# A change to a kernel

A Trainium2 kernel in raw Bass. Each change is traced through the code before it is run; then its result is given, and at the end why.

## The inputs

From the reference program:

~~~python
kernel_name = 'mk_cond_resid_d2_seqx_r4_aac9f7'
~~~

The reference program's inputs, by name, type and shape:

~~~text
x: float32 [8, 512, 256]
cond_256: float32 [8, 64]
L0_cond_Wqkv: float32 [768, 256]
L0_cond_bqkv: float32 [768]
L0_cond_Wout: float32 [256, 256]
L0_cond_bout: float32 [256]
L0_cond_Wc1: float32 [256, 320]
L0_cond_bc1: float32 [256]
L0_cond_Wc2: float32 [16, 256]
L0_cond_bc2: float32 [16]
L0_cond_We1: float32 [256, 64]
L0_cond_be1: float32 [256]
L0_cond_We2: float32 [256, 256]
L0_cond_be2: float32 [256]
L0_cond_ln_g: float32 [256]
L0_cond_ln_b: float32 [256]
L1_cond_rms_w: float32 [256]
L1_cond_wg_W: float32 [256, 8]
L1_cond_wg_b: float32 [8]
L1_cond_gg_W: float32 [64, 8]
L1_cond_gg_b: float32 [8]
L1_cond_W1: float32 [8, 256, 512]
L1_cond_b1: float32 [8, 512]
L1_cond_W2: float32 [8, 512, 512]
L1_cond_b2: float32 [8, 512]
L1_cond_W3: float32 [8, 512, 256]
L1_cond_b3: float32 [8, 256]
~~~

## The kernel

This version passes the check below. Parts that the changes do not touch are left out, as marked.

~~~python
from contextlib import ExitStack
import numpy as np
import concourse.bass as bass
from concourse import mybir
P = 128
B, S, E = 8, 512, 256
H, HD = 16, 16
CD = 64
NX, M = 8, 512
T = B * S
ET = E // P
TT = S // P
G = 4
# ... lines 14 to 17 left out
Q_PARTS = (0, 0, 1)
K_PARTS = (0, 1, 0)
STACK = HD * len(Q_PARTS)
ROW_HALF = P // 2
SHIFT_UNIT = 32768.0
PSCALE = 8.0
# ... lines 24 to 29 left out
CAP = T + TS
ROW = E + 16
VW = E + HD
CW, DEST = E, E + NX
PADS = (S + TS) // P
WEIGHTS = (ET + M // P) * M + M // P * E
LAYERS = {"w1": (0, M), "w2": (ET * M, M), "w3": ((ET + M // P) * M, E)}
HALF = WEIGHTS // 2
QUARTER = WEIGHTS // 4
WSCALE = 16.0
# ... lines 40 to 42 left out
I32 = mybir.dt.int32
ALU = mybir.AluOpType
ACT = mybir.ActivationFunctionType
X = mybir.AxisListType.X
# ... lines 47 to 63 left out
def program(nc, dram, out):
    with ExitStack() as ctx:
        def sb(name, shape, dt=F32):
            return ctx.enter_context(nc.sbuf_tensor(name, shape, dt))
# ... lines 68 to 75 left out
        parts_dram = nc.dram_tensor("parts_dram", [2, 2 * E, S], F16).ap()
# ... lines 77 to 83 left out
def after(engine, semaphore, count):
    if not (isinstance(count, int) and count == 0):
        engine.wait_ge(semaphore, count)
SHIFTS_AT = {14: (0, 1), 2: (1, 0), 6: (2, 0), 10: (3, 0)}
PLAN = {
    0: [("coh", 0, 0)],
    1: [("ot", 3, -1), ("v", 0, 1)],
    2: [("at", 1, -1), ("v", 1, 1)],
    3: [("v", 2, 1), ("op", 0, -1)],
# ... lines 93 to 113 stand in the diff
        return []
    i, ahead = SHIFTS_AT[s % SLOTS]
    b = s // SLOTS + ahead
    return [("mt", i, b)] if 0 <= b < B else []
def tasks(s):
    early = [(what, 0, 0) for what in SETUP_PLAN.get(s, [])]
    here = [(what, i, s // SLOTS + ahead) for what, i, ahead in PLAN[s % SLOTS]]
    return early + [t for t in here if 0 <= t[2] < B]
# ... lines 122 to 131 left out
def attention(nc, dram, banks, w, start, region, expert, first_row, raw, raw_in, xs, parts_dram, out):
    with ExitStack() as own:
        def sb(name, shape, dt=F32):
            return own.enter_context(nc.sbuf_tensor(name, shape, dt))
        def sem(name):
            return own.enter_context(nc.semaphore(name))
        wox, bvx = sb("wox", [P, ET, E + NX]), sb("bvx", [P, VW])
        w = dict(w, wo=wox[:, :, 0:E], bv=bvx[:, 0:E])
        w.update({n: sb("w_" + n, INPUTS[n]) for n in FIRST_LOADS + SECOND_LOADS + THIRD_LOADS if n not in w})
        high = {n: sb(n + "_hi", [P, ET, VW if n == "wv" else E], F16) for n in SPLIT}
# ... lines 142 to 148 stand in the diff
        fp, sq, fpT = sb("fp", [B, E]), sb("sq", [B, E]), sb("fpT", [P, ET, B])
        lg, st = sb("lg", [B, S]), sb("st", [B, 8])
        fa = sb("fa", [P, TT, B])
        ident = sb("ident16", [P, P], F16)
        ones, ones16, tri16 = sb("ones", [P, P]), sb("ones16", [P, P], F16), sb("tri16", [P, P], F16)
# ... lines 154 to 161 left out
        shift = sb("shift", [G, 2, S], F16)
# ... lines 163 to 165 left out
        z, ez = sb("z", [P, TT, H]), sb("ez", [P, TT, H])
        coh = sb("coh", [P, 2, TT, H])
        div, rdiv = sb("div", [P, TT, G]), sb("rdiv", [P, TT, G])
# ... lines 169 to 188 stand in the diff
        used, number = sb("used", [P, NO]), sb("number", [P, NO])
        owned = sb("owned", [P, NO, NX])
        x_in, xr_in = sem("x_in"), sem("xr_in")
        first_in, second_in, third_in, bias_in = sem("first_in"), sem("second_in"), sem("third_in"), sem("bias_in")
        w_high, w_low, wg_set, wgr_set, boc_set = sem("w_high"), sem("w_low"), sem("wg_set"), sem("wgr_set"), sem("boc_set")
        cleared, ones_set, bank_cleared, fields_set = sem("cleared"), sem("ones_set"), sem("bank_cleared"), sem("fields_set")
        max_set, field_exp, field_set = sem("max_set"), sem("field_exp"), sem("field_set")
        fp_set = sem("fp_set")
        x_hi, x_lo = sem("x_hi"), sem("x_lo")
        parts_high, parts_done = sem("parts_high"), sem("parts_done")
        parts_out, stack_in = sem("parts_out"), sem("stack_in")
        a_ready, a_read, b_ready, b_read = sem("a_ready"), sem("a_read"), sem("b_ready"), sem("b_read")
        mx_split, shift_in = sem("mx_split"), sem("shift_in")
        slots_free, out_copied = sem("slots_free"), sem("out_copied")
# ... lines 203 to 210 stand in the diff
        block = own.enter_context(nc.Block())
        def evicted(engine, t):
            side, no = USES[t]
            engine.wait_ge(misc_read[side], no + 1)
        @block.sync
        def _(sp):
            def load(names, done):
                for n in names:
                    sp.dma_start(w[n][tuple(slice(None) for _ in w[n].shape)], dram[n]).then_inc(done, 16)
            def load_x(b):
                sp.dma_start(xT[:, :, :], dram["xT"][:, :, b * S:(b + 1) * S]).then_inc(x_in, 16)
            def write_parts(b):
                sp.wait_ge(parts_done, 4 * b + 4)
# ... lines 224 to 239 stand in the diff
                    .then_inc(rows_kept, 16)
            def fill(end):
                sp.dma_start(xs[bass.ds(end, S + TS), :].rearrange("(p r) n -> p r n", r=PADS), pads[:, :, :])\
                    .then_inc(filled, 16)
            load_x(0)
            load(FIRST_LOADS, first_in)
            load(THIRD_LOADS, third_in)
# ... lines 247 to 254 stand in the diff
                        load_x(b + 3)
                    if 0 <= b - 1:
                        keep_rows(b - 1)
                    if 0 <= b < B:
                        sp.dma_start(xr[:, :, 0:E], dram["x"][:, b * TT:(b + 1) * TT, :]).then_inc(xr_in, 16)
                if at == 15 and 0 <= b + 2 < B:
                    write_parts(b + 2)
                if s == -1:
                    sp.wait_ge(fields_set, 1)
                    sp.dma_start(xs[NX * CAP:NX * CAP + TS, :].rearrange("(p r) n -> p r n", r=TS // P),
                                 pads[:, 0:TS // P, :]).then_inc(filled, 16)
                if s == 6 * SLOTS + 8:
                    for half in range(2):
                        sp.dma_start(raw[:, half, :], dram["we"][:, 0, half * HALF:(half + 1) * HALF]).then_inc(raw_in[half], 16)
                    for n in ("b1", "b2"):
                        sp.dma_start(w[n][:, :, :], dram[n]).then_inc(bias_in, 16)
                if s == (B - 1) * SLOTS + 12:
                    sp.wait_ge(ends_set, 1)
# ... lines 273 to 280 left out
        def _(pool):
# ... lines 282 to 292 left out
            def fade(i, b):
                evicted(pool, ("ot", 2 * i + 1, b))
                c = slice(i * E // 2, (i + 1) * E // 2)
                pool.wait_ge(fv_set, b + 1)
                nc.gpsimd.tensor_tensor(att[:, :, c], att[:, :, c], fv[:, :, c], ALU.add).then_inc(faded, 1)
            def field_values(b):
                evicted(pool, ("vs", 0, b))
                evicted(pool, ("fa", 0, 0))
# ... lines 301 to 315 stand in the diff
                    for t in range(TT):
                        pool.indirect_dma_start(out=xs, out_offset=bass.IndirectOffsetOnAxis(ap=slot[:, i, t:t + 1], axis=0),
                                                in_=rows[:, t, :], in_offset=None).then_inc(scattered, 16)
            nc.gpsimd.memset(ones[:, :], 1.0).then_inc(cleared, 1)
            nc.gpsimd.memset(v[:, :, :, 0:H, SUM:SUM + 1], 1.0).then_inc(cleared, 1)
# ... lines 321 to 326 stand in the diff
            nc.gpsimd.memset(pads[:, :, :], 0.0).then_inc(cleared, 1)
# ... lines 328 to 334 stand in the diff
            for s in range(FIRST, LAST):
                b, at = s // SLOTS, s % SLOTS
                if at == 1 and 0 <= b < B:
                    evicted(pool, ("coh", 0, b))
                    nc.gpsimd.tensor_scalar(z[:, :, :], z[:, :, :], -88.0, None, ALU.max).then_inc(z_ready, 1)
                if at == 2:
                    if 0 <= b - 1 < B:
                        fade(1, b - 1)
                    if 0 <= b < B:
# ... lines 344 to 361 stand in the diff
        def _(pe):
            def a_tile(s, n):
                h = s // TT % NG * G + head_of(n, True)
                at, par, no = s % TT, s // SLOTS % 2, s * G + n
                if no >= A_RING:
                    pe.wait_ge(a_read, no - A_RING + 1)
                if s % SLOTS == 0 and n == 0:
                    pe.wait_ge(stack_in, READS * (s // SLOTS + 1))
# ... lines 370 to 372 left out
            def b_tile(s, n):
                h = s // TT % NG * G + n
                at, par, no = s % TT, s // SLOTS % 2, s * G + n
                if no >= B_RING:
                    pe.wait_ge(b_read, no - B_RING + 1)
                if at == 0 and n == 0:
                    pe.wait_ge(shift_in, 32 * (s // TT + 1))
                r = slice(h % 2 * ROW_HALF, h % 2 * ROW_HALF + STACK + 1)
                nc.tensor.matmul(b_bank[no % B_RING][:, :], k[r, par, h // 2, at * P:(at + 1) * P], q[r, par, h // 2, :],
                                 start=True, stop=True).then_inc(b_ready, 1)
            def pv(s):
                g, jt, par = s // TT % NG, s % TT, s // SLOTS % 2
                pe.wait_ge(b_read, (s + 1) * G)
# ... lines 386 to 395 stand in the diff
                last.then_inc(slots_free, 1)
            def inputs_ready(t):
                what, i, b = t
                if what in ("pj", "c1", "v"):
# ... lines 400 to 406 stand in the diff
                elif what == "cond":
                    pe.wait_ge(second_in, 16 * len(SECOND_LOADS))
                elif what in ("wog", "gg"):
                    pe.wait_ge(boc_set, 2)
                    pe.wait_ge(wgr_set, 1)
                elif what == "fp":
                    evicted(pe, ("cond", 0, 0))
                elif what == "fpT":
                    pe.wait_ge(fp_set, 1)
                elif what == "field":
                    evicted(pe, ("fpT", 0, 0))
                    pe.wait_ge(third_in, 16 * len(THIRD_LOADS))
                elif what == "fa":
                    pe.wait_ge(field_set, 1)
                elif what == "coh":
                    evicted(pe, ("c1", 0, b))
# ... lines 423 to 433 stand in the diff
                    pe.wait_ge(faded, 2 * b + i + 1)
                elif what == "op":
                    evicted(pe, ("at", 0, b))
                    evicted(pe, ("at", 1, b))
                    evicted(pe, ("wog", 0, 0))
# ... lines 439 to 445 stand in the diff
                    done = nc.tensor.matmul(out_ap, a, c, start=(first and n == 0), stop=(last and n == 2),
                                            skip_group_check=True)
                return done
            def turned(m, src):
                for t in range(TT):
                    last = nc.tensor.transpose(m[:, t * P:(t + 1) * P], src(t), w["ident"][:, :])
                return last
            def product(t):
# ... lines 454 to 458 left out
                if what in ("pj", "c1"):
                    n = "wc1x" if what == "c1" else "wq" if i < ET else "wk"
                    f = slice(i % ET * P, (i % ET + 1) * P)
                    for e in range(ET):
                        last = thirds(m[:, :], high[n][:, e, f], low[n][:, e, f], x_high[:, b % 2, e, :], x_low[:, b % 2, e, :],
                                      e == 0, e == ET - 1, False)
                elif what == "v":
                    r = slice(i * P, (i + 1) * P)
                    for e in range(ET):
                        last = thirds(m[:, 0:VW], high["wv"][:, e, :], low["wv"][:, e, :], x_high[:, b % 2, e, r],
                                      x_low[:, b % 2, e, r], e == 0, e == ET - 1, True)
                elif what == "cond":
                    for f in range(ET):
                        nc.tensor.matmul(m[:, f * B:(f + 1) * B], w["we1"][:, f * P:(f + 1) * P], w["cT"][:, :],
                                         start=(f == 0), stop=True, skip_group_check=True)
                        last = nc.tensor.matmul(m[:, (ET + f) * B:(ET + f + 1) * B], w["wc1c"][:, f * P:(f + 1) * P],
                                                w["cT"][:, :], start=False, stop=True, skip_group_check=True)
                elif what == "wog":
# ... lines 477 to 480 left out
                    for e in range(ET):
                        last = nc.tensor.matmul(m[:, ET * NX:(ET + 1) * NX], bocr[:, e, :], wgr[:, e, :],
                                                start=False, stop=(e == ET - 1), skip_group_check=True)
                elif what == "gg":
                    for c in range(B):
                        last = nc.tensor.matmul(m[:, c * NX:(c + 1) * NX], crep[:, c, :], w["gg"][:, :],
                                                start=(c == 0), stop=True, skip_group_check=True)
                elif what == "fp":
                    for e in range(ET):
                        last = nc.tensor.matmul(m[0:B, 0:E], e1[:, e, :], w["we2"][:, e, :], start=(e == 0), stop=(e == ET - 1))
                elif what == "fpT":
                    for e in range(ET):
                        last = nc.tensor.transpose(m[:, e * B:(e + 1) * B], fp[:, e * P:(e + 1) * P], w["ident"][0:B, 0:B])
                elif what == "field":
                    for e in range(ET):
                        last = nc.tensor.matmul(m[0:B, :], fpT[:, e, :], w["pe"][:, e, :], start=(e == 0), stop=(e == ET - 1))
                elif what == "fa":
                    for t2 in range(TT):
                        last = nc.tensor.transpose(m[:, t2 * B:(t2 + 1) * B], lg[:, t2 * P:(t2 + 1) * P], w["ident"][0:B, 0:B])
                elif what == "coh":
                    for t2 in range(TT):
                        for e in range(ET):
                            last = nc.tensor.matmul(m[:, t2 * H:(t2 + 1) * H], hT[:, e, t2 * P:(t2 + 1) * P],
# ... lines 504 to 512 stand in the diff
                        last = nc.tensor.transpose(turned_shift[:, t2 * P:(t2 + 1) * P], mxp[:, i % 2, t2, :], ident[:, :])
                elif what == "ot":
                    last = turned(m, lambda t2: oT[:, t2 * P:(t2 + 1) * P])
                elif what == "at":
                    last = turned(m, lambda t2: att[:, t2, i * P:(i + 1) * P])
                elif what == "op":
                    for e in range(ET):
                        last = nc.tensor.matmul(m[:, 0:E + NX], attT[:, e, i * P:(i + 1) * P], wox[:, e, :],
                                                start=(e == 0), stop=(e == ET - 1))
                elif what == "count":
                    marks = both[:, :, :].rearrange("p t e -> p (t e)")
                    nc.tensor.matmul(m[:, 0:TT * NX], tri16[:, :], marks, start=True, stop=True, skip_group_check=True)
                    for t2 in range(1, TT + 1):
                        last = nc.tensor.matmul(m[:, t2 * NX:(TT + 1) * NX], ones16[:, :], marks[:, 0:(TT + 1 - t2) * NX],
                                                start=False, stop=(t2 == TT), skip_group_check=True)
                last.then_inc(misc_ready[side], 1)
# ... lines 529 to 544 left out
        def _(act):
            def ready(t):
                side, no = USES[t]
                act.wait_ge(misc_ready[side], no + 1)
                return misc[side], misc_read[side]
            def split_weights(n):
                act.wait_ge(*((first_in, 16 * len(FIRST_LOADS)) if n in FIRST_LOADS else (third_in, 16 * len(THIRD_LOADS))))
                nc.scalar.activation(high[n][:, :, 0:E], w[n][:, :, :], ACT.Copy, scale=PSCALE).then_inc(w_high, 1)
            def split_x(b):
# ... lines 554 to 557 left out
                nc.scalar.activation(x_high[:, b % 2, :, :], xT[:, :, :], ACT.Copy).then_inc(x_hi, 1)
            def take(t):
                what, i, b = t
                if what == "pj":
                    m, done = ready(t)
                    after(act, parts_done, 4 * b)
                    nc.scalar.activation(full[:, i, :], m[:, :], ACT.Identity, scale=1.0 / PSCALE,
                                         bias=w["bq" if i < ET else "bk"][:, i % ET:i % ET + 1]).then_inc(done, 1)
                elif what == "c1":
# ... lines 567 to 572 stand in the diff
                elif what == "cond":
                    m, done = ready(t)
                    for f in range(ET):
                        nc.scalar.activation(e1[:, f, :], m[:, f * B:(f + 1) * B], ACT.Relu, bias=w["be1"][:, f:f + 1])
                    for f in range(ET):
                        last = nc.scalar.activation(cbias[:, f, :], m[:, (ET + f) * B:(ET + f + 1) * B], ACT.Identity,
                                                    bias=w["bc1"][:, f:f + 1])
                    last.then_inc(done, 1)
                elif what == "field":
                    m, done = ready(t)
                    act.wait_ge(max_set, 1)
                    nc.scalar.activation(lg[:, :], m[0:B, :], ACT.Exp, bias=st[:, 5:6], accum_out=st[:, 6:7]).then_inc(done, 1)
            def copy_out(s):
                act.wait_ge(slots_free, s + 1)
                if s // TT > 0:
                    step = s // TT - 1
# ... lines 589 to 600 stand in the diff
                    if n == 0:
                        after(act, slots_free, max(s - TT + 1, 0))
                    act.wait_ge(b_ready, no + 1)
                    nc.scalar.activation(pr[:, s % TT, n, :], b_bank[no % B_RING][:, :], ACT.Exp, scale=SCALE).then_inc(b_read, 1)
            for n in SECOND_LOADS:
                act.dma_start(w[n][tuple(slice(None) for _ in w[n].shape)], dram[n]).then_inc(second_in, 16)
# ... lines 607 to 609 left out
            for s in range(FIRST, LAST):
                b, at = s // SLOTS, s % SLOTS
# ... lines 612 to 616 left out
                if at % TT == 0 and scored(s - 1):
                    copy_out(s - 1)
                if 4 <= at < 8 and 0 <= b - 1 < B:
# ... lines 620 to 632 stand in the diff
                    act.wait_ge(z_ready, b + 1)
                    nc.scalar.activation(ez[:, :, :], z[:, :, :], ACT.Exp, scale=-1.0).then_inc(ez_ready, 1)
                if at == 4 and 0 < b + 2 < B:
                    split_x(b + 2)
        @block.vector
        def _(dve):
            V = nc.vector
            n_link = [0]
            def chain(ins):
                n_link[0] += 1
                ins.then_inc(link, 1)
                dve.wait_ge(link, n_link[0])
            def reduce_head(s, n):
# ... lines 646 to 648 left out
                V.tensor_reduce(mx[:, g % 2, s % TT, c:c + 1], a_bank[no % A_RING][:, :], X, ALU.max).then_inc(a_read, 1)
            def split_maxima(g):
                dve.wait_ge(a_read, (g + 1) * TT * G)
                V.tensor_scalar(mxp[:, g % 2, :, :], mx[:, g % 2, :, :], -1.0 / SHIFT_UNIT, None, ALU.mult).then_inc(mx_split, 1)
            def newton(r, t, m):
                chain(V.tensor_tensor(t, r, r, ALU.mult))
                chain(V.scalar_tensor_tensor(t, t, -0.5, m, ALU.mult, ALU.mult))
                chain(V.scalar_tensor_tensor(r, t, 1.5, r, ALU.add, ALU.mult))
            def first_guess(r, t, m):
                chain(V.tensor_scalar(t.bitcast(I32), m.bitcast(I32), 1, None, ALU.arith_shift_right))
                chain(V.tensor_scalar(r.bitcast(I32), t.bitcast(I32), -1.0, float(0x5f3759df), ALU.mult, ALU.add))
            def take(t):
# ... lines 661 to 676 stand in the diff
                                          w["gate_b"][:, 0:1, :].to_broadcast([P, B, NX]), ALU.add))
                    V.tensor_tensor(gb, gb, w["gate_b"][:, 1:2, :].to_broadcast([P, B, NX]), ALU.add).then_inc(done, 1)
                    dve.wait_ge(done, no + 1)
                elif what == "fp":
                    chain(V.tensor_tensor(fp[:, :], m[0:B, 0:E], w["be2"][:, :], ALU.add))
                    chain(V.reduce_sum(st[:, 0:1], fp[:, :], axis=X))
                    V.tensor_scalar(st[:, 1:2], st[:, 0:1], 1.0 / E, None, ALU.mult).then_inc(done, 1)
                    dve.wait_ge(done, no + 1)
# ... lines 685 to 692 left out
                    V.tensor_tensor(fp[:, :], fp[:, :], w["ln_b"][:, :], ALU.add).then_inc(fp_set, 1)
# ... lines 694 to 713 left out
                elif what == "op":
# ... lines 715 to 717 left out
                    V.tensor_tensor(rows[:, i, 0:E + NX], m[:, 0:E + NX], xr[:, i, :], ALU.add).then_inc(done, 1)
                elif what == "count":
                    chain(V.tensor_tensor(row[:, :, :], start[:, None, :].to_broadcast([P, TT, NX]),
                                          m[:, 0:TT * NX].rearrange("p (t e) -> p t e", t=TT), ALU.add))
                    V.tensor_tensor(start[:, :], start[:, :], m[:, TT * NX:(TT + 1) * NX], ALU.add).then_inc(done, 1)
                    dve.wait_ge(done, no + 1)
                    if b == B - 2:
                        V.tensor_copy(iend[:, :], start[:, :]).then_inc(ends_set, 1)
                elif what == "ot":
                    dve.wait_ge(coh_set, b + 1)
                    o = m[:, :].rearrange("p (t h r) -> p t h r", t=TT, h=G)
                    chain(V.tensor_tensor(div[:, :, :], o[:, :, :, SUM], coh[:, b % 2, :, i * G:(i + 1) * G], ALU.mult))
                    chain(V.reciprocal(rdiv[:, :, :], div[:, :, :]))
                    V.tensor_tensor(att[:, :, i * G * HD:(i + 1) * G * HD].rearrange("p t (h d) -> p t h d", h=G),
                                    o[:, :, :, 0:HD], rdiv[:, :, :, None].to_broadcast([P, TT, G, HD]), ALU.mult)\
                        .then_inc(done, 1)
            def over_experts(a):
# ... lines 735 to 779 stand in the diff
                chain(V.tensor_scalar(icount[:, :], counted[:, :], float(TS - 1), None, ALU.add))
                chain(V.tensor_scalar(icount[:, :], icount[:, :], TS.bit_length() - 1, None, ALU.arith_shift_right))
                chain(V.tensor_copy(tiles[:, :], icount[:, :]))
                chain(V.tensor_scalar(tiles[:, :], tiles[:, :], 1.0, None, ALU.max))
                chain(V.tensor_copy(ends[:, :], tiles[:, :]))
                for e in range(1, NX):
                    chain(V.tensor_tensor(ends[:, e:e + 1], ends[:, e:e + 1], ends[:, e - 1:e], ALU.add))
# ... lines 787 to 793 left out
                chain(V.tensor_tensor(owned[:, :, :], w["count"][:, None, 0:NX].to_broadcast([P, NO, NX]),
                                      number[:, :, None].to_broadcast([P, NO, NX]), ALU.is_equal))
                chain(V.tensor_tensor(owned[:, :, :], owned[:, :, :], moved[:, None, :].to_broadcast([P, NO, NX]), ALU.mult))
                chain(V.reduce_sum(number[:, :], owned[:, :, :], axis=X))
                chain(V.tensor_scalar(used[:, :], w["count"][:, :], ends[:, NX - 1:NX], None, ALU.is_lt))
                chain(V.scalar_tensor_tensor(number[:, :], w["count"][:, :], float(TS), number[:, :], ALU.mult, ALU.subtract))
# ... lines 800 to 812 left out
            V.tensor_copy(crep[:, :, :], w["cT"][:, :, None].to_broadcast([CD, B, P])).then_inc(boc_set, 1)
            V.tensor_copy(bocr[:, :, :], w["boc"][:, :, None].to_broadcast([P, ET, P])).then_inc(boc_set, 1)
            for f in range(ET):
                chain(V.tensor_scalar(wgr[:, f, :], w["wg"][:, f, :], w["rms_w"][:, f:f + 1], None, ALU.mult))
            V.memset(sq[:, 0:1], 0.0).then_inc(wgr_set, 1)
            V.tensor_scalar(high["wv"][:, :, E:E + NX], wgr[:, :, :], PSCALE, None, ALU.mult).then_inc(wg_set, 1)
            dve.wait_ge(wg_set, 1)
# ... lines 820 to 826 stand in the diff
                b, at = s // SLOTS, s % SLOTS
                if s == -18:
                    split_weights("wc1x")
                    split_weights("wv")
                for t in shift_task(s):
                    split_maxima(t[2] * NG + t[1])
                if scored(s + LEAD):
                    reduce_head(s + LEAD, 0)
# ... lines 835 to 848 stand in the diff
    MT = M // P
    SUB = TS // P
    with ExitStack() as own:
        def sb(name, shape, dt=F32):
            return own.enter_context(nc.sbuf_tensor(name, shape, dt))
        def sem(name):
            return own.enter_context(nc.semaphore(name))
# ... lines 856 to 861 left out
        x_in, turned, x_hi, x_lo = sem("xt_in"), sem("xt_turned"), sem("x_hi"), sem("x_lo")
        made = [sem(f"layer{i}") for i in range(3)]
        full = [sem(f"full{i}") for i in range(2)]
        hi = [sem(f"hi{i}") for i in range(2)]
# ... lines 866 to 889 left out
        def _(sp):
            def load(i):
                row = sp.value_load(first_row[0:1, bass.ds(i, 1)], min_val=0, max_val=NX * CAP)
                sp.dma_start(x[:, :, :], xs[bass.ds(row, TS), 0:E].rearrange("(s p) e -> p s e", p=P)).then_inc(x_in, 16)
            def load_tag(i, par):
                row = sp.value_load(first_row[0:1, bass.ds(i, 1)], min_val=0, max_val=NX * CAP)
# ... lines 896 to 1096 left out
def kernel(**inputs):
# ... lines 1098 to 1102 left out
    for n, shape in INPUTS.items():
        assert list(arrays[n].shape) == shape, n
        dram[n] = nc.dram_tensor("in_" + n, shape, F32, kind="ExternalInput").ap()
# ... lines 1106 to 1121 left out
    dest = np.arange(T, dtype=np.float32).reshape(-1, P).T
# ... lines 1123 to 1152 left out
~~~

## The check

Each version is built for the chip and then run in the instruction-level simulator with its race detector on. The run must end, and the outputs must be finite and agree with the reference within bounds. A version can fail by a data race, a semaphore race, a deadlock, NaN or inf, wrong values, a read of memory that it has not written, or a refusal by the build. The simulator fills memory that was never written with NaN and refuses most reads of bytes that still belong to an earlier tile.

## Change 1, to the kernel above

~~~diff
--- before.py
+++ after.py
@@ -93,21 +93,21 @@
     4: [("op", 1, -1)],
     5: [("ot", 0, 0), ("op", 2, -1)],
     6: [("op", 3, -1)],
-    7: [("vs", 0, 0)],
+    7: [("vs", 0, 0), ("c1", 0, 1)],
     8: [("pj", 0, 2)],
     9: [("ot", 1, 0), ("v", 3, 1)],
     10: [("pj", 1, 2)],
-    11: [("at", 0, 0), ("count", 0, -1)],
-    12: [("pj", 2, 2)],
-    13: [("ot", 2, 0), ("c1", 0, 1)],
-    14: [("pj", 3, 2)],
+    11: [("at", 0, 0)],
+    12: [("pj", 2, 2), ("count", 0, -1)],
+    13: [("ot", 2, 0), ("pj", 3, 2)],
+    14: [],
     15: [("c1", 1, 1)],
 }
 SETUP_PLAN = {-17: ["cond", "wog"], -16: ["gg", "fp"], -12: ["fpT"], -11: ["field"], -9: ["fa"]}
-ROUTE_AT = {7: [0], 8: [1, 2], 9: [3], 10: [4], 11: [5]}
+ROUTE_AT = {(9, 0): 0, (10, 1): 1, (11, 0): 2, (11, 1): 3, (12, 0): 4, (13, 1): 5}
 SLOTS = NG * TT
 LEAD = 6
-FIRST, LAST = -28, B * SLOTS + 13
+FIRST, LAST = -28, B * SLOTS + 15
 READS = 16 * 2 * 2 * len(Q_PARTS)
 def shift_task(s):
     if s % SLOTS not in SHIFTS_AT:
@@ -142,7 +142,8 @@
         low = {n: sb(n + "_lo", [P, ET, VW if n == "wv" else E], F16) for n in SPLIT}
         wgr = sb("wgr", [P, ET, NX])
         bocr = sb("bocr", [P, ET, P])
-        crep = sb("crep", [CD, B, P])
+        early = sb("early", [P, B * P])
+        crep = early[0:CD, :].rearrange("c (b p) -> c b p", p=P)
         gbias = sb("gbias", [P, B, NX])
         cbias = sb("cbias", [P, ET, B])
         e1 = sb("e1", [P, ET, B])
@@ -169,20 +170,23 @@
         att = sb("att", [P, TT, E])
         attT = sb("attT", [P, ET, S])
         vsum, fv = sb("vsum", [P, E]), sb("fv", [P, TT, E])
+        vhalf = early[:, 0:2 * E].rearrange("p (t h d) -> p t h d", t=2, d=HD)
+        vpart = early[:, 2 * E:3 * E]
         xr = sb("xr", [P, TT, E + NX])
         rows = sb("rows", [P, TT, ROW])
         pads = sb("pads", [P, PADS, ROW])
         dest = sb("dest_rows", [P, T // P], I32)
-        slot = sb("slot", [P, 2, TT], I32)
+        slot, place = sb("slot", [P, 2, TT], I32), sb("place", [P, 2, TT])
         iend = sb("iend", [P, NX], I32)
         squared = sb("squared", [P, TT, E], BF16)
-        ssq, ms, rstd, t4 = (sb(n, [P, TT]) for n in ("ssq", "ms", "rstd", "t4"))
+        ssq, ms, rstd, power = (sb(n, [P, TT]) for n in ("ssq", "ms", "rstd", "power"))
+        best_logit, total, inverse, first_key, second_key = (
+            sb(n, [P, TT]) for n in ("best_logit", "total", "inverse", "first_key", "second_key"))
         top = sb("top", [P, 2, TT])
         hot = sb("hot", [P, 2, TT, NX])
-        logit, gate, left, key, row = (sb(n, [P, TT, NX]) for n in ("logit", "gate", "left", "key", "row"))
+        logit, gate, left, key, row, part = (sb(n, [P, TT, NX]) for n in ("logit", "gate", "left", "key", "row", "part"))
         both = sb("both", [P, TT, NX], F16)
         picked = sb("picked", [P, 2, TT, NX])
-        place = sb("place", [P, 2, TT])
         NO = TILES_MAX + 2
         icount = sb("icount", [P, NX], I32)
         counted, tiles, ends, moved = (sb(n, [P, NX]) for n in ("counted", "tiles", "ends", "moved"))
@@ -203,8 +207,11 @@
         misc_ready, misc_read = [sem("ready0"), sem("ready1")], [sem("read0"), sem("read1")]
         z_ready, ez_ready, coh_set = sem("z_ready"), sem("ez_ready"), sem("coh_set")
         fv_set, faded, xr_ready = sem("fv_set"), sem("faded"), sem("xr_ready")
-        squares, logits_set, gate_exp = sem("squares"), sem("logits_set"), sem("gate_exp")
+        squares, logit_link, logits_set, gate_exp = sem("squares"), sem("logit_link"), sem("logits_set"), sem("gate_exp")
+        best_set, hot_set, row_link, picked_set = sem("best_set"), sem("hot_set"), sem("row_link"), sem("picked_set")
+        v_set, vhalf_set, vpart_set = sem("v_set"), sem("vhalf_set"), sem("vpart_set")
         marked, placed, scattered = sem("marked"), sem("placed"), sem("scattered")
+        slot_set = sem("slot_set")
         rows_kept, ends_set, filled = sem("rows_kept"), sem("ends_set"), sem("filled")
         link = sem("link")
         a_bank, b_bank, pv_bank, misc = banks[0:3], banks[3:5], banks[5], banks[6:8]
@@ -224,16 +231,21 @@
                 for c in range(2):
                     sp.dma_start(parts_dram[c].rearrange("(i p) n -> p i n", p=P), parts[:, c, :, :])\
                         .then_inc(parts_out, 16)
-            def read_stacks(b):
+            def read_stacks(b, j):
                 sp.wait_ge(parts_out, 32 * (b + 1))
                 if b >= 2:
                     sp.wait_ge(b_ready, (b - 1) * SLOTS * G)
                 for half in range(2):
-                    for j in range(len(Q_PARTS)):
-                        r = slice(half * ROW_HALF + j * HD, half * ROW_HALF + (j + 1) * HD)
-                        for stack, c, first in ((q, Q_PARTS[j], 0), (k, K_PARTS[j], E)):
-                            here = parts_dram[c][first:first + E, :].rearrange("(i two d) n -> two d i n", two=2, d=HD)
-                            sp.dma_start(stack[r, b % 2, :, :], here[half]).then_inc(stack_in, 16)
+                    r = slice(half * ROW_HALF + j * HD, half * ROW_HALF + (j + 1) * HD)
+                    for stack, c, first in ((q, Q_PARTS[j], 0), (k, K_PARTS[j], E)):
+                        here = parts_dram[c][first:first + E, :].rearrange("(i two d) n -> two d i n", two=2, d=HD)
+                        sp.dma_start(stack[r, b % 2, :, :], here[half]).then_inc(stack_in, 16)
+            def store_shift(g, b):
+                evicted(sp, ("mt", g, b))
+                for half in range(2):
+                    r = half * ROW_HALF + STACK
+                    sp.dma_start(q[r:r + 1, b % 2, 2 * g:2 * g + 2, :], shift[2 * half:2 * half + 2, g % 2, :])\
+                        .then_inc(shift_in, 16)
             def keep_rows(b):
                 evicted(sp, ("op", 3, b))
                 sp.dma_start(out[b * S:(b + 1) * S, :].rearrange("(t p) e -> p t e", p=P), rows[:, :, 0:E])\
@@ -247,8 +259,10 @@
             sp.wait_ge(ones_set, 2)
             for s in range(FIRST, LAST):
                 b, at = s // SLOTS, s % SLOTS
-                if at == 1 and 0 <= b + 1 < B:
-                    read_stacks(b + 1)
+                for t in shift_task(s):
+                    store_shift(t[1], t[2])
+                if 1 <= at < 4 and 0 <= b + 1 < B:
+                    read_stacks(b + 1, at - 1)
                 if at == 7:
                     if 1 <= b + 3 < B:
                         sp.wait_ge(x_lo, b + 3)
@@ -301,15 +315,61 @@
                 after(pool, faded, 2 * b)
                 nc.gpsimd.tensor_tensor(fv[:, :, :], vsum[:, None, :].to_broadcast([P, TT, E]),
                                         fa[:, :, b:b + 1].to_broadcast([P, TT, E]), ALU.mult).then_inc(fv_set, 1)
+            def bias_values(i, b):
+                evicted(pool, ("v", i, b))
+                pool.wait_ge(boc_set, 3)
+                here = v[:, b % 2, i, :, 0:HD]
+                nc.gpsimd.tensor_tensor(here, here, bvx[:, :].rearrange("p (h d) -> p h d", d=HD), ALU.add).then_inc(v_set, 1)
+            def sum_values(b):
+                pool.wait_ge(v_set, TT * (b + 1))
+                evicted(pool, ("gg", 0, 0))
+                nc.gpsimd.tensor_tensor(vhalf[:, :, :, :], v[:, b % 2, 0:2, 0:H, 0:HD], v[:, b % 2, 2:4, 0:H, 0:HD], ALU.add)\
+                    .then_inc(vhalf_set, 1)
+                pool.wait_ge(vhalf_set, b + 1)
+                nc.gpsimd.tensor_tensor(vpart[:, :].rearrange("p (h d) -> p h d", d=HD), vhalf[:, 0, :, :], vhalf[:, 1, :, :],
+                                        ALU.add).then_inc(vpart_set, 1)
+            def scale_logits(b):
+                n = 3 * b
+                pool.wait_ge(squares, TT * (b + 1))
+                nc.gpsimd.tensor_scalar(ms[:, :], ssq[:, :], 1.0 / E, 1e-6, ALU.mult, ALU.add).then_inc(logit_link, 1)
+                pool.wait_ge(logit_link, n + 1)
+                nc.gpsimd.tensor_tensor(rstd[:, :], ms[:, :], power[:, :], ALU.pow).then_inc(logit_link, 1)
+                pool.wait_ge(logit_link, n + 2)
+                nc.gpsimd.tensor_tensor(logit[:, :, :], rows[:, :, E:E + NX], rstd[:, :, None].to_broadcast([P, TT, NX]),
+                                        ALU.mult).then_inc(logit_link, 1)
+                pool.wait_ge(logit_link, n + 3)
+                evicted(pool, ("gg", 0, 0))
+                nc.gpsimd.tensor_tensor(logit[:, :, :], logit[:, :, :], gbias[:, b:b + 1, :].to_broadcast([P, TT, NX]),
+                                        ALU.add).then_inc(logits_set, 1)
+            def lower_logits(b):
+                pool.wait_ge(best_set, b + 1)
+                nc.gpsimd.tensor_tensor(logit[:, :, :], logit[:, :, :], best_logit[:, :, None].to_broadcast([P, TT, NX]),
+                                        ALU.subtract).then_inc(logits_set, 1)
+            def mark(b):
+                pool.wait_ge(hot_set, b + 1)
+                nc.gpsimd.tensor_tensor(both[:, :, :], hot[:, 0, :, :], hot[:, 1, :, :], ALU.add).then_inc(marked, 1)
+            def weigh_rows(b):
+                n = 2 * b
+                pool.wait_ge(marked, b + 1)
+                nc.gpsimd.tensor_tensor(part[:, :, :], gate[:, :, :], inverse[:, :, None].to_broadcast([P, TT, NX]), ALU.mult)\
+                    .then_inc(row_link, 1)
+                evicted(pool, ("count", 0, b))
+                nc.gpsimd.tensor_tensor(picked[:, :, :, :], hot[:, :, :, :], row[:, None, :, :].to_broadcast([P, 2, TT, NX]),
+                                        ALU.mult).then_inc(picked_set, 1)
+                nc.gpsimd.tensor_copy(rows[:, :, DEST].bitcast(I32), dest[:, b * TT:(b + 1) * TT])
+                pool.wait_ge(row_link, n + 1)
+                nc.gpsimd.tensor_tensor(rows[:, :, CW:CW + NX], both[:, :, :], part[:, :, :], ALU.mult).then_inc(row_link, 1)
             def keep_gate_inputs(b):
                 pool.wait_ge(xr_in, 16 * (b + 1))
                 pool.wait_ge(third_in, 16 * len(THIRD_LOADS))
                 nc.gpsimd.tensor_tensor(xr[:, :, 0:E], xr[:, :, 0:E], w["bo"][:, None, :].to_broadcast([P, TT, E]), ALU.add)
-                for i in range(TT):
-                    evicted(pool, ("v", i, b))
+                pool.wait_ge(v_set, TT * (b + 1))
                 nc.gpsimd.tensor_copy(xr[:, :, E:E + NX], v[:, b % 2, :, H, 0:NX]).then_inc(xr_ready, 1)
             def scatter(b):
                 pool.wait_ge(placed, b + 1)
+                nc.gpsimd.tensor_copy(slot[:, :, :], place[:, :, :]).then_inc(slot_set, 1)
+                pool.wait_ge(slot_set, b + 1)
+                pool.wait_ge(row_link, 2 * b + 2)
                 if b == B - 1:
                     pool.wait_ge(filled, 16 * (NX + 1))
                 for i in range(2):
@@ -321,6 +381,7 @@
             nc.gpsimd.memset(rows[:, :, :], 0.0).then_inc(cleared, 1)
             nc.gpsimd.memset(ssq[:, :], 0.0).then_inc(cleared, 1)
             nc.gpsimd.memset(ones16[:, :], 1.0).then_inc(cleared, 1)
+            nc.gpsimd.memset(power[:, :], -0.5).then_inc(cleared, 1)
             nc.gpsimd.memset(bvx[:, E + NX:VW], 0.0).then_inc(cleared, 1)
             nc.gpsimd.memset(high["wv"][:, :, E + NX:VW], 0.0).then_inc(cleared, 1)
             nc.gpsimd.memset(low["wv"][:, :, E + NX:VW], 0.0).then_inc(cleared, 1)
@@ -328,7 +389,7 @@
             pool.wait_ge(second_in, 16 * len(SECOND_LOADS))
             nc.gpsimd.tensor_copy(ident[:, :], w["ident"][:, :]).then_inc(cleared, 1)
             nc.gpsimd.tensor_scalar(region[:, :], w["count"][:, 0:NX], float(CAP), None, ALU.mult).then_inc(cleared, 1)
-            pool.wait_ge(cleared, 11)
+            pool.wait_ge(cleared, 12)
             nc.gpsimd.tensor_copy(pads[:, :, DEST].bitcast(I32), w["pad_dest"][:, :]).then_inc(fields_set, 1)
             pool.wait_ge(third_in, 16 * len(THIRD_LOADS))
             nc.gpsimd.tensor_copy(tri16[:, :], w["tri"][:, :]).then_inc(cleared, 1)
@@ -344,18 +405,32 @@
                         pool.wait_ge(ez_ready, b + 1)
                         nc.gpsimd.tensor_scalar(coh[:, b % 2, :, :], ez[:, :, :], 1e-8 / KEEP, (1.0 + 1e-8) / KEEP,
                                                 ALU.mult, ALU.add).then_inc(coh_set, 1)
+                for t in tasks(s - 1):
+                    if t[0] == "v":
+                        bias_values(t[1], t[2])
                 if at == 5 and 0 <= b + 2 < B:
                     split_x(b + 2)
-                if at == 8 and 0 <= b < B:
-                    field_values(b)
+                if at == 6 and 0 <= b < B:
+                    sum_values(b)
+                if at == 8:
+                    if 0 <= b - 1 < B:
+                        scale_logits(b - 1)
+                    if 0 <= b < B:
+                        field_values(b)
                 for t in tasks(s - 1):
                     if t[0] == "pj":
                         split_projection(t[1], t[2])
-                if at == 9 and 0 <= b < B:
-                    keep_gate_inputs(b)
+                if at == 9 and 0 <= b - 1 < B:
+                    lower_logits(b - 1)
                 if at == 10 and 0 <= b < B:
                     fade(0, b)
+                if at == 11 and 0 <= b < B:
+                    keep_gate_inputs(b)
                 if at == 12 and 0 <= b - 1 < B:
+                    mark(b - 1)
+                if at == 13 and 0 <= b - 1 < B:
+                    weigh_rows(b - 1)
+                if at == 14 and 0 <= b - 1 < B:
                     scatter(b - 1)
             pool.wait_ge(scattered, 16 * 2 * TT * B)
         @block.tensor
@@ -386,10 +461,9 @@
                 if jt == 0:
                     after(pe, out_copied, s // TT)
                 if s % SLOTS == 0:
-                    pe.wait_ge(cleared, 11)
+                    pe.wait_ge(cleared, 12)
                     pe.wait_ge(bank_cleared, 1)
-                    for i in range(TT):
-                        evicted(pe, ("v", i, s // SLOTS))
+                    pe.wait_ge(v_set, TT * (s // SLOTS + 1))
                 for h in range(G):
                     last = nc.tensor.matmul(pv_bank[HW * h:HW * h + SUM + 1, :], v[:, par, jt, g * G + h, :], pr[:, jt, h, :],
                                             start=(jt == 0), stop=(jt == TT - 1), tile_position=(0, HW * h))
@@ -400,7 +474,7 @@
                     pe.wait_ge(x_lo, b + 1)
                 if what == "v":
                     pe.wait_ge(wg_set, 2)
-                    pe.wait_ge(cleared, 11)
+                    pe.wait_ge(cleared, 12)
                 if what in ("pj", "c1", "v"):
                     pe.wait_ge(w_low, 1 + SPLIT.index("wc1x" if what == "c1" else "wv" if what == "v" else
                                                       "wq" if i < ET else "wk"))
@@ -423,11 +497,10 @@
                     evicted(pe, ("c1", 1, b))
                     pe.wait_ge(third_in, 16 * len(THIRD_LOADS))
                 elif what == "vs":
-                    for t2 in range(TT):
-                        evicted(pe, ("v", t2, b))
+                    pe.wait_ge(vpart_set, b + 1)
                 elif what == "mt":
                     pe.wait_ge(mx_split, b * NG + i + 1)
-                    pe.wait_ge(cleared, 11)
+                    pe.wait_ge(cleared, 12)
                 elif what == "ot":
                     pe.wait_ge(out_copied, b * NG + i + 1)
                 elif what == "at":
@@ -439,7 +512,7 @@
                     pe.wait_ge(third_in, 16 * len(THIRD_LOADS))
                 elif what == "count":
                     pe.wait_ge(marked, b + 1)
-                    pe.wait_ge(cleared, 12)
+                    pe.wait_ge(cleared, 13)
             def thirds(out_ap, wh, wl, xh, xl, first, last, swap):
                 for n, (wp, xp) in enumerate(((wh, xh), (wl, xh), (wh, xl))):
                     a, c = (xp, wp) if swap else (wp, xp)
@@ -504,9 +577,7 @@
                                                     w["wc2"][:, e, :], start=(t2 == 0 and e == 0), stop=(e == ET - 1),
                                                     skip_group_check=True)
                 elif what == "vs":
-                    for t2 in range(TT):
-                        last = nc.tensor.matmul(m[:, 0:E].rearrange("p (h d) -> p h d", h=H), ones[:, :],
-                                                v[:, b % 2, t2, 0:H, 0:HD], start=(t2 == 0), stop=(t2 == TT - 1))
+                    last = nc.tensor.matmul(m[:, 0:E], ones[:, :], vpart[:, :], start=True, stop=True)
                 elif what == "mt":
                     turned_shift = m[0:G, 0:S // 2].bitcast(F16)
                     for t2 in range(TT):
@@ -567,6 +638,10 @@
                     m, done = ready(t)
                     nc.scalar.activation(hT[:, i, :], m[:, :], ACT.Tanh, scale=1.0 / PSCALE,
                                          bias=cbias[:, i, b:b + 1]).then_inc(done, 1)
+                elif what == "v":
+                    m, done = ready(t)
+                    nc.scalar.activation(v[:, b % 2, i, :, 0:HD], m[:, 0:VW].rearrange("p (h d) -> p h d", d=HD), ACT.Copy,
+                                         scale=1.0 / PSCALE).then_inc(done, 1)
                 elif what == "at":
                     m, done = ready(t)
                     nc.scalar.activation(attT[:, i, :], m[:, :], ACT.Copy).then_inc(done, 1)
@@ -589,12 +664,6 @@
                     side, no = USES["ot", step % NG, step // NG]
                     act.wait_ge(misc_ready[side], no + 1)
                 nc.scalar.activation(oT[:, :], pv_bank[:, :], ACT.Copy).then_inc(out_copied, 1)
-            def store_shift(g, b):
-                evicted(act, ("mt", g, b))
-                for half in range(2):
-                    r = half * ROW_HALF + STACK
-                    act.dma_start(q[r:r + 1, b % 2, 2 * g:2 * g + 2, :], shift[2 * half:2 * half + 2, g % 2, :])\
-                        .then_inc(shift_in, 16)
             def exps(s, ns):
                 for n in ns:
                     no = s * G + n
@@ -620,13 +689,11 @@
                     evicted(act, ("op", at - 4, b - 1))
                     nc.scalar.activation(squared[:, at - 4, :], rows[:, at - 4, 0:E], ACT.Square,
                                          accum_out=ssq[:, at - 4:at - 3]).then_inc(squares, 1)
-                if at == 9 and 0 <= b - 1 < B:
-                    act.wait_ge(logits_set, b)
+                if at == 10 and 0 <= b - 1 < B:
+                    act.wait_ge(logits_set, 2 * b)
                     nc.scalar.activation(gate[:, :, :], logit[:, :, :], ACT.Exp).then_inc(gate_exp, 1)
                 if scored(s):
                     exps(s, (2, 3))
-                for t in shift_task(s):
-                    store_shift(t[1], t[2])
                 for t in tasks(s):
                     take(t)
                 if at == 1 and 0 <= b < B:
@@ -661,16 +728,14 @@
                 what, i, b = t
                 side, no = USES[t]
                 m, done = misc[side], misc_read[side]
-                if what in ("pj", "c1", "at", "cond"):
+                if what in ("pj", "c1", "v", "at", "cond"):
                     return
                 dve.wait_ge(misc_ready[side], no + 1)
-                if what == "v":
-                    V.scalar_tensor_tensor(v[:, b % 2, i, :, 0:HD], m[:, 0:VW].rearrange("p (h d) -> p h d", d=HD), 1.0 / PSCALE,
-                                           bvx[:, :].rearrange("p (h d) -> p h d", d=HD), ALU.mult, ALU.add).then_inc(done, 1)
-                elif what == "wog":
+                if what == "wog":
                     V.tensor_copy(wox[:, :, E:E + NX], m[:, 0:ET * NX].rearrange("p (f e) -> p f e", f=ET))
                     V.tensor_copy(bvx[:, E:E + NX], m[:, ET * NX:(ET + 1) * NX]).then_inc(done, 1)
                     dve.wait_ge(done, no + 1)
+                    V.memset(sq[:, 1:2], 0.0).then_inc(boc_set, 1)
                 elif what == "gg":
                     gb = gbias[:, :, :]
                     chain(V.tensor_tensor(gb, m[:, 0:B * NX].rearrange("p (b e) -> p b e", b=B),
@@ -735,45 +800,33 @@
                 return a[:, :, None].to_broadcast([P, TT, NX])
             def numbers():
                 return w["count"][:, None, 0:NX].to_broadcast([P, TT, NX])
-            def best(i, src):
-                chain(V.tensor_reduce(top[:, i, :], src[:, :, :], X, ALU.max))
-                chain(V.tensor_tensor(key[:, :, :], src[:, :, :], over_experts(top[:, i, :]), ALU.is_lt))
-                chain(V.scalar_tensor_tensor(key[:, :, :], key[:, :, :], float(NX), numbers(), ALU.mult, ALU.add))
-                chain(V.tensor_reduce(t4[:, :], key[:, :, :], X, ALU.min))
             def route_batch(step, b):
                 if step == 0:
-                    dve.wait_ge(squares, TT * (b + 1))
-                    chain(V.tensor_scalar(ms[:, :], ssq[:, :], 1.0 / E, 1e-6, ALU.mult, ALU.add))
-                    first_guess(rstd[:, :], t4[:, :], ms[:, :])
-                    newton(rstd[:, :], t4[:, :], ms[:, :])
+                    dve.wait_ge(logits_set, 2 * b + 1)
+                    V.tensor_reduce(best_logit[:, :], logit[:, :, :], X, ALU.max).then_inc(best_set, 1)
                 elif step == 1:
-                    newton(rstd[:, :], t4[:, :], ms[:, :])
-                    newton(rstd[:, :], t4[:, :], ms[:, :])
+                    dve.wait_ge(gate_exp, b + 1)
+                    if b > 0:
+                        dve.wait_ge(row_link, 2 * b)
+                    chain(V.reduce_sum(total[:, :], gate[:, :, :], axis=X))
+                    V.reciprocal(inverse[:, :], total[:, :])
+                    chain(V.tensor_reduce(top[:, 0, :], gate[:, :, :], X, ALU.max))
                 elif step == 2:
-                    chain(V.tensor_tensor(logit[:, :, :], rows[:, :, E:E + NX], over_experts(rstd), ALU.mult))
-                    chain(V.tensor_tensor(logit[:, :, :], logit[:, :, :],
-                                          gbias[:, b:b + 1, :].to_broadcast([P, TT, NX]), ALU.add))
-                    chain(V.tensor_reduce(t4[:, :], logit[:, :, :], X, ALU.max))
-                    V.tensor_tensor(logit[:, :, :], logit[:, :, :], over_experts(t4), ALU.subtract).then_inc(logits_set, 1)
+                    chain(V.tensor_tensor(key[:, :, :], gate[:, :, :], over_experts(top[:, 0, :]), ALU.is_lt))
+                    chain(V.scalar_tensor_tensor(key[:, :, :], key[:, :, :], float(NX), numbers(), ALU.mult, ALU.add))
+                    chain(V.tensor_reduce(first_key[:, :], key[:, :, :], X, ALU.min))
                 elif step == 3:
-                    dve.wait_ge(gate_exp, b + 1)
-                    chain(V.reduce_sum(t4[:, :], gate[:, :, :], axis=X))
-                    chain(V.reciprocal(t4[:, :], t4[:, :]))
-                    chain(V.tensor_tensor(gate[:, :, :], gate[:, :, :], over_experts(t4), ALU.mult))
+                    chain(V.tensor_tensor(hot[:, 0, :, :], numbers(), over_experts(first_key), ALU.is_equal))
+                    chain(V.scalar_tensor_tensor(left[:, :, :], hot[:, 0, :, :], -2.0, gate[:, :, :], ALU.mult, ALU.add))
+                    chain(V.tensor_reduce(top[:, 1, :], left[:, :, :], X, ALU.max))
                 elif step == 4:
-                    best(0, gate)
-                    chain(V.tensor_tensor(hot[:, 0, :, :], numbers(), over_experts(t4), ALU.is_equal))
-                    chain(V.scalar_tensor_tensor(left[:, :, :], hot[:, 0, :, :], -2.0, gate[:, :, :], ALU.mult, ALU.add))
-                    best(1, left)
-                    chain(V.tensor_tensor(hot[:, 1, :, :], numbers(), over_experts(t4), ALU.is_equal))
-                    V.tensor_tensor(both[:, :, :], hot[:, 0, :, :], hot[:, 1, :, :], ALU.add).then_inc(marked, 1)
+                    chain(V.tensor_tensor(key[:, :, :], left[:, :, :], over_experts(top[:, 1, :]), ALU.is_lt))
+                    chain(V.scalar_tensor_tensor(key[:, :, :], key[:, :, :], float(NX), numbers(), ALU.mult, ALU.add))
+                    chain(V.tensor_reduce(second_key[:, :], key[:, :, :], X, ALU.min))
+                    V.tensor_tensor(hot[:, 1, :, :], numbers(), over_experts(second_key), ALU.is_equal).then_inc(hot_set, 1)
                 elif step == 5:
-                    chain(V.tensor_tensor(picked[:, :, :, :], hot[:, :, :, :],
-                                          row[:, None, :, :].to_broadcast([P, 2, TT, NX]), ALU.mult))
-                    chain(V.reduce_sum(place[:, :, :], picked[:, :, :, :], axis=X))
-                    V.tensor_copy(slot[:, :, :], place[:, :, :])
-                    V.tensor_tensor(rows[:, :, CW:CW + NX], both[:, :, :], gate[:, :, :], ALU.mult)
-                    V.tensor_copy(rows[:, :, DEST].bitcast(I32), dest[:, b * TT:(b + 1) * TT]).then_inc(placed, 1)
+                    dve.wait_ge(picked_set, b + 1)
+                    V.reduce_sum(place[:, :, :], picked[:, :, :, :], axis=X).then_inc(placed, 1)
             def tile_table():
                 end = start[:, :]
                 chain(V.tensor_tensor(counted[:, :], end, region[:, :], ALU.subtract))
@@ -820,7 +873,7 @@
             V.scalar_tensor_tensor(low["wv"][:, :, E:E + NX], wgr[:, :, :], PSCALE, high["wv"][:, :, E:E + NX],
                                    ALU.mult, ALU.subtract).then_inc(wg_set, 1)
             chain(V.tensor_copy(dest[:, :], w["dest"][:, :]))
-            dve.wait_ge(cleared, 11)
+            dve.wait_ge(cleared, 12)
             chain(V.tensor_copy(start[:, :], region[:, :]))
             dve.wait_ge(third_in, 16 * len(THIRD_LOADS))
             for s in range(FIRST, LAST):
@@ -835,14 +888,15 @@
                     reduce_head(s + LEAD, 1)
                 for t in shift_task(s):
                     take(t)
+                if (at, 0) in ROUTE_AT and 0 <= b - 1 < B:
+                    route_batch(ROUTE_AT[at, 0], b - 1)
                 if scored(s + LEAD):
                     reduce_head(s + LEAD, 2)
                     reduce_head(s + LEAD, 3)
                 for t in tasks(s):
                     take(t)
-                for step in ROUTE_AT.get(at, []):
-                    if 0 <= b - 1 < B:
-                        route_batch(step, b - 1)
+                if (at, 1) in ROUTE_AT and 0 <= b - 1 < B:
+                    route_batch(ROUTE_AT[at, 1], b - 1)
             tile_table()
 STREAMED = ["first"] + ["splits"] * (NX - 4) + ["last", "after"]
 def experts(nc, banks, dram, w, raw, split, raw_in, expert, first_row, xs, out):
~~~

### Trace

1. Hunks in order.
 - PLAN, ROUTE_AT and LAST: c1 moves to slot 7, count to 12, pj 3 to 13; routing becomes (slot, half) keyed; the loop gains 2 slots.
 - Buffers: `early` [128,1024] backs crep, vhalf and vpart; new place, power, best_logit, total, inverse, keys, part.
 - Semaphores: logit_link, best_set, hot_set, row_link, picked_set, v_set, vhalf_set, vpart_set, slot_set.
 - SP: read_stacks is split by j over slots 1 to 3; store_shift moves from ACT to SP.
 - Pool: bias_values, sum_values, scale_logits, lower_logits, mark and weigh_rows are new; keep_gate_inputs moves from slot 9 to 11; `cleared` gains one count.
 - PE: cleared 12/13, pv waits v_set, vs becomes one matmul on vpart.
 - ACT evicts "v" into the v buffer; gate Exp moves to slot 10 with logits_set 2b.
 - DVE: "v" is gone, a third boc_set increment appears, route steps are rewritten.

2. `early`. crep is [64, 8, 128] over columns 0 to 1023, vhalf columns 0 to 511, vpart 512 to 767. Does vhalf overwrite crep before gg reads it? `sum_values` has `evicted(pool, ("gg", 0, 0))`, and that eviction follows the gg matmuls. vpart of b+1 against PE's vs of b: `field_values(b)` waits `evicted(pool, ("vs", 0, b))` earlier on Pool. vhalf to vpart is covered by `pool.wait_ge(vhalf_set, b + 1)`. PE reads vpart after vpart_set.

3. Counts. `memset(power)` makes the first group 12, and tri16 becomes 13; all printed waits are raised to 12 and 13. boc_set reaches 2 from crep and bocr, and 3 only after `dve.wait_ge(done, no + 1)` for the bvx copy; `bias_values` waits 3. Pool has waited cleared 12, second_in and third_in, and DVE waited third_in before its loop.

4. Route for b=0, run in slots 16 to 30. Pool scale_logits at 24 waits squares 4, steps logit_link 1, 2, 3, then logits_set 1. DVE (9,0) waits 1 and gives best_set 1. Pool lower_logits gives logits_set 2, and ACT at slot 10 waits 2b with b=1, which is 2. DVE (10,1) waits gate_exp 1, (12,0) gives hot_set 1, Pool mark gives marked 1, PE count runs at slot 28, Pool weigh_rows waits its eviction, picked_set 1, DVE (13,1) gives placed 1, and scatter follows at slot 30. Each wait points to an earlier event, so no cycle shows. The middle trip has the same waits, with the counts of b batches added. The last, b=7, scatters at slot 142, inside LAST = 143.

5. Reuse in that chain. part, row and picked of b+1: DVE step 1 has `dve.wait_ge(row_link, 2 * b)`, so it waits for Pool's final rows product of the previous batch before hot changes. `both` is rewritten by mark after weigh_rows waited the earlier count eviction. logit is rewritten after squares of the next batch, which ACT issues after its previous Exp, and after best_set was waited on Pool. inverse is read only after hot_set, which follows the reciprocal on DVE. `rows` against an earlier scatter depends on left-out lines of DVE "op", which is not decisive.

6. Operands. GpSimd touches no PSUM here: its new inputs, v, bvx, gate, hot, rows and gbias among them, are all SBUF. ACT reads PSUM m[:, 0:VW] (272 fp32, 1088 bytes, one bank) and writes SBUF. The Trainium skill's GPSIMD page warns that consecutive Pool instructions do not synchronise the Q7 cores; these work on equal partitions and dependent pairs carry waits.

7. store_shift on SP. At slot 14 SP waits the mt eviction, then writes q; PE b_tile waits shift_in. read_stacks over slots 1 to 3 still sums to READS before the batch's first a_tile.

8. The v buffer has two halves. ACT writes `v[:, b % 2, i, :, 0:HD]`, all 17 groups, so block H is included. Readers of half 0 for batch 0, after the in-place add of bias_values: pv on PE, sum_values at Pool slot 6, and `tensor_copy(xr[:, :, E:E + NX], v[:, b % 2, :, H, 0:NX])` in keep_gate_inputs(0) at Pool slot 11. The next writer of half 0 is ACT take of ("v", 0, 2), from `1: [("ot", 3, -1), ("v", 0, 1)]`, at s=17. Is that write ordered after the copy?

9. Waits ahead of the write. ACT waits misc_ready; PE's inputs_ready for v 0 waits x_lo for batch 2 (Pool split at slot 5), wg_set, cleared and w_low, all older than slot 11. Other Pool signals that PE, ACT or DVE consume earlier:
 - `fade(0, 0)` gives faded 1 at Pool slot 10, which precedes the copy in the new order; PE's at 0 uses it at slot 11.
 - v_set 8 for pv(16): bias_values(3, 1) runs at the start of Pool slot 10, also before the copy.
 - xr_ready is the copy's own increment; the batch-0 consumer that needs it is "op", first at s=19 (`3: [("v", 2, 1), ("op", 0, -1)]`), too late.
 - faded 2 is fade(1, 0) at Pool slot 18; PE's at 1 is at slot 18, too late for v 0 but enough for v 1.
 - z_ready 2 at Pool slot 17: ACT waits it after `for t in tasks(s): take(t)`, hence after the write.
 - parts_done 12 after Pool slot 14: consumed by SP `write_parts(2)` at slot 15, whose stacks reach PE only for batch 2; ACT pj(., 2) waits only 8.

10. Does marked close it? count(b-3) runs on PE at slot 12 of batch b-2 and waits a mark issued on Pool at slot 12, after keep_gate_inputs(b-2) at 11. For b=3 that is count(0) at s=28, before v(0,3) at s=33: ordered. For b=2 it would be count(-1), which `0 <= t[2] < B` drops. So only the pair of batches 0 and 2 is open.

11. The earlier code for the same pair: keep_gate_inputs(0) ran at Pool slot 9, before fade(0, 0) at 10, and PE's `pe.wait_ge(faded, 2 * b + i + 1)` for at 0 carried that order to v(0, 2). Moving the copy behind fade(0) removed this edge. Left-out lines (ACT 612 to 616, the PE loop, split_projection) could add an edge, but no printed line does.

12. Weighing. The route chain, shared buffer and counts close. What remains is a write after read on v half 0, tile 0, block H: Pool's keep_gate_inputs(0) against ACT's v(0, 2). Several slots separate them in time, so values would probably be right, but engines run independently and no semaphore chain orders the pair; the race detector is expected to report it. The forecast is a data race.

Verdict before the run: it fails with a data race (chance of passing: 30 in 100).

### Result

The version failed with a data race.

~~~text
RaceCondition: Single-core race (core 0)
WRITE(v) without proper synchronization with prior op READ(v) which is Pool instruction #58, but this WRITE is only synchronized with Pool instructions through #54.
Prior Instruction I-601 :  PL TensorCopy wait:S[v_set]>=4 out=[dt.float32@xr_set+256:[[1056, 128], [264, 4], [1, 8]]] in=[dt.float32@v_set+272:[[2312, 128], [289, 4], [1, 8]]]  update:S[xr_ready]++1
Current Instruction I-6152 : ACT Activation wait:S[ready0]>=23 out=[dt.float32@v_set:[[2312, 128], [17, 17], [1, 16]]] in=[dt.float32@bank6_set:[[512, 128], [1, 272]], 0, 0.125, 0] func=ActivationFunctionType.Copy  update:S[read0]++1
~~~

## Trying a fix

Steps 8, 9 and 12 found this. The prior READ is Pool #58, the copy into `xr` in keep_gate_inputs(0); the ACT Activation writing `v` is v(0, 2), synchronised only through Pool #54. The copy's own `xr_ready` count supplies the missing edge.

~~~diff
--- before.py
+++ after.py
@@ -641,4 +641,5 @@
                 elif what == "v":
                     m, done = ready(t)
+                    after(act, xr_ready, max(b - 1, 0))
                     nc.scalar.activation(v[:, b % 2, i, :, 0:HD], m[:, 0:VW].rearrange("p (h d) -> p h d", d=HD), ACT.Copy,
                                          scale=1.0 / PSCALE).then_inc(done, 1)
~~~

Writing batch b reuses the half of batch b - 2, whose copy brings `xr_ready` to b - 1, so the wait orders every such write; batches 0 and 1 wait for nothing. The copy stands at Pool slot 11 of batch b - 2, the first write at slot 1 of batch b - 1, so no cycle is expected. The routing from slot 24 on may hide a second fault; its printed waits close, though reuse of `rows` and `slot` likely rests on left-out scatter waits. Chance of passing: 85 in 100.

The patched version passed the check.

The run confirms that the wait on `xr_ready` closes the race and that the routing which the first stop hid passes as well; the patched version was not run on a chip. The patch cures the fault. Its wait matters for ("v", 0, 2) and is redundant elsewhere. It gives up ACT's freedom to evict that tile before Pool's copy. Moving `keep_gate_inputs` back ahead of `fade(0, b)` would be another place. The forecast's scatter waits rest on left-out lines, as it says.

## Why change 1 failed

The rule comes from the message: a write must be ordered after the earlier read of the same bytes. In the passing kernel the copy ran at slot 9, before the fade, so PE's `faded` wait for ("at", 0, 0) carried it, through `misc_ready`, to DVE, which wrote `v` in that kernel. The change also gave that write to ACT.

A chip could be harmed (not run): engines synchronise only by semaphores, says the Trainium skill's architecture page, and a late `xr_in` could delay the copy past the write, giving batch 0 wrong gate inputs.

The trace in hindsight. The forecast was right. Steps 8 to 10 decided it: step 9 found that `faded` 1 precedes the copy and that `xr_ready` is consumed only at s=19, and step 10 limited the gap to batches 0 and 2.

Step 1 is false in a detail: "new place". `place` was already allocated as [P, 2, TT]; its line only moved.

Step 11 left open whether left-out lines add an edge; the result settles that none does. Step 5 left `rows` against an earlier scatter to left-out lines; the patched version's pass settles that for the checker only.

To carry over. When a read on one engine is moved behind an instruction whose semaphore used to carry its order to the buffer's next writer, look for another signal after the read that the writer meets first. Check the first reuse of the buffer separately, since a chain that covers later batches may be dropped there.
